# A change to a kernel

A Trainium2 kernel in raw Bass for eight cores. Each change is traced through the code before it is run; then its result is given, and at the end why.

## The inputs

From the reference program:

~~~python
kernel_name = 'mk_recurrent_d1_jaxref_1024_5ef590'
def setup_inputs(seed: int = 0):
    np.random.seed(seed)
    _w = jnp.asarray
    def _L0_attn_setup():
        import jax, jax.numpy as jnp
        import numpy as np
        B, L, D = (32, 2048, 1024)
        key = jax.random.key(seed)
        ks = jax.random.split(key, 6)
        x = jax.random.normal(ks[0], (B, L, D), dtype=jnp.float32)
        lam0 = jax.random.uniform(ks[1], (D,), minval=0.7, maxval=0.9, dtype=jnp.float32)
        lambda_log = jnp.log(lam0)
        gamma = jnp.ones((D,), dtype=jnp.float32)
        scale = 1.0 / np.sqrt(D)
        W_in = jax.random.normal(ks[2], (D, D), dtype=jnp.float32) * scale
        b_in = jnp.zeros((D,), dtype=jnp.float32)
        W_out = jax.random.normal(ks[3], (D, D), dtype=jnp.float32) * scale
        b_out = jnp.zeros((D,), dtype=jnp.float32)
        return {'x': x, 'lambda_log': lambda_log, 'gamma': gamma, 'W_in': W_in, 'b_in': b_in, 'W_out': W_out, 'b_out': b_out}
    _L0_attn_in = _L0_attn_setup()
    def _L0_ffn_setup():
        import jax, jax.numpy as jnp
        import numpy as np
        DIM = 1024
        HIDDEN = 3072
        SCALE = 1.0 / 127.0
        def _dequant(w_int, dtype):
            return w_int.astype(dtype) * jnp.asarray(SCALE, dtype)
        key = jax.random.key(seed)
        k_x, k_g, k_u, k_d = jax.random.split(key, 4)
        x = jax.random.normal(k_x, (4, 2048, DIM), dtype=jnp.float32)
        w_gate = jax.random.randint(k_g, (HIDDEN, DIM), -127, 128, dtype=jnp.int32)
        w_up = jax.random.randint(k_u, (HIDDEN, DIM), -127, 128, dtype=jnp.int32)
        w_down = jax.random.randint(k_d, (DIM, HIDDEN), -127, 128, dtype=jnp.int32)
        return {'x': x, 'w_gate': w_gate, 'w_up': w_up, 'w_down': w_down}
    _L0_ffn_in = _L0_ffn_setup()
    _d = {
        "L0_attn_x": _L0_attn_in["x"],
        "L0_attn_lambda_log": _L0_attn_in["lambda_log"],
        "L0_attn_gamma": _L0_attn_in["gamma"],
        "L0_attn_W_in": _L0_attn_in["W_in"],
        "L0_attn_b_in": _L0_attn_in["b_in"],
        "L0_attn_W_out": _L0_attn_in["W_out"],
        "L0_attn_b_out": _L0_attn_in["b_out"],
        "L0_ffn_w_gate": _L0_ffn_in["w_gate"],
        "L0_ffn_w_up": _L0_ffn_in["w_up"],
        "L0_ffn_w_down": _L0_ffn_in["w_down"],
    }
    _x0 = _d["L0_attn_x"]
    _d["L0_attn_x"] = jax.random.normal(jax.random.fold_in(jax.random.key(seed), 1), (2, 16384, 1024), dtype=_x0.dtype)
    del _x0
    return _d
~~~

## The kernel

This version passes the check below. Lines that stand in the diff are not repeated here, as marked.

~~~python
import contextlib
import numpy as np
import ml_dtypes
import concourse.bass as bass
# ... lines 5 to 10 stand in the diff
D = 1024
H = 3072
T = 512
NT = 8
NK = D // 128
NHC = H // 128
# ... lines 17 to 49 stand in the diff
    s_sb = sb("s_sb", [128, 4 * D], BF16)
# ... lines 51 to 485 stand in the diff
        def _(eng):
            tensor_prog(eng)
        @block.vector
        def _(eng):
            vector_prog(eng)
        @block.scalar
        def _(eng):
            scalar_prog(eng)
        @block.sync
        def _(eng):
            sync_prog(eng)
        @block.gpsimd
        def _(eng):
            gpsimd_prog(eng)
    ctx.close()
    return nc
def make_in_maps(inputs):
    x = np.ascontiguousarray(np.asarray(inputs["L0_attn_x"], dtype=np.float32))
    lam_log = np.asarray(inputs["L0_attn_lambda_log"], dtype=np.float32)
    gamma = np.asarray(inputs["L0_attn_gamma"], dtype=np.float32)
    w_in = np.asarray(inputs["L0_attn_W_in"], dtype=np.float32)
    b_in = np.asarray(inputs["L0_attn_b_in"], dtype=np.float32)
    w_out = np.asarray(inputs["L0_attn_W_out"], dtype=np.float32)
    b_out = np.asarray(inputs["L0_attn_b_out"], dtype=np.float32)
# ... lines 510 to 530 stand in the diff
    for core in range(8):
        b, q = core // 4, core % 4
        own = x[b, q * 4096:(q + 1) * 4096, :]
        if q > 0:
            warm = x[b, q * 4096 - WARM: q * 4096, :]
            mask = np.ones((128, 1), dtype=np.float32)
        else:
            warm = x[b, 0:WARM, :]
            mask = np.zeros((128, 1), dtype=np.float32)
        m = dict(shared)
        m["xe"] = np.ascontiguousarray(np.concatenate([warm, own], axis=0))
        m["mask"] = mask
        in_maps.append(m)
    return in_maps
def kernel(**inputs):
    nc = build_nc()
    in_maps = make_in_maps(inputs)
    res = run_bass_kernel_spmd(nc, in_maps, core_ids=list(range(8)))
    out = np.empty((2, 16384, D), dtype=np.float32)
    for core in range(8):
        b, q = core // 4, core % 4
        out[b, q * 4096:(q + 1) * 4096, :] = res.results[core]["out"]
    return out
~~~

## The check

Each version is built for the chip and then run in the instruction-level simulator with its race detector on. The run must end, and the outputs must be finite and agree with the reference within bounds. A version can fail by a data race, a semaphore race, a deadlock, NaN or inf, wrong values, a read of memory that it has not written, or a refusal by the build. The simulator fills memory that was never written with NaN and refuses most reads of bytes that still belong to an earlier tile.

## Change 1, to the kernel above

~~~diff
--- before.py
+++ after.py
@@ -5,6 +5,7 @@
 import concourse.mybir as mybir
 from concourse.bass_utils import run_bass_kernel_spmd
 F32 = mybir.dt.float32
+F16 = mybir.dt.float16
 BF16 = mybir.dt.bfloat16
 AF = mybir.ActivationFunctionType
 ALU = mybir.AluOpType
@@ -17,33 +18,36 @@
 NGU = H // 256
 WARM = 256
 QINV = 1.0 / 127.0
-NSETUP_A = 16 * 3
-NSETUP_S = 16 * 5
+NRING = 3
+NSETUP = 16 * 7
+BORD = (2, 3, 0, 1, 4, 5, 6, 7)
+C_WTR = 12
+C_WIN = 16
 def build_nc():
     nc = bass.Bass("TRN2", target_bir_lowering=False)
     di = lambda name, sh, dt=F32: nc.dram_tensor(name, sh, dt, kind="ExternalInput").ap()
     xe = di("xe", [NT * T + WARM, D])
-    win_t = di("win_t", [D, D])
-    wout_t = di("wout_t", [D, D])
-    wgu_t = di("wgu_t", [D, 2 * H], BF16)
-    wd_t = di("wd_t", [H, D], BF16)
+    win_t = di("win_t", [128, NK * D])
+    wout_t = di("wout_t", [128, NK * D])
+    wgu_t = di("wgu_t", [NGU * 128, NK * 512], F16)
+    wd_t = di("wd_t", [128, NHC * D], BF16)
     ll_h = di("ll", [128, NK])
     gam_h = di("gam", [128, NK])
     bin_h = di("bin", [128, NK])
     bout_h = di("bout", [1, D])
     mask_h = di("mask", [128, 1])
-    ident_h = di("ident", [128, 128])
-    ones_h = di("ones1", [1, 128], BF16)
+    ident_h = di("ident", [128, 128], F16)
+    eps_h = di("epsv", [128, 1])
     out_h = nc.dram_tensor("out", [NT * T, D], F32, kind="ExternalOutput").ap()
     ctx = contextlib.ExitStack()
     sb = lambda name, sh, dt: ctx.enter_context(nc.sbuf_tensor(name, sh, dt))
     winT = sb("winT", [128, NK * D], BF16)
     woutT = sb("woutT", [128, NK * D], BF16)
-    wgubuf = [sb(f"wgubuf{i}", [128, NK * 512], BF16) for i in range(2)]
+    wgubuf = [sb(f"wgubuf{i}", [128, NK * 512], F16) for i in range(NRING)]
     wdfull = sb("wdfull", [128, NHC * D], BF16)
     xbuf = [sb(f"xbuf{i}", [128, 4 * D], F32) for i in range(2)]
-    xnb = sb("xnb", [128, 4 * D], F32)
-    xnbT = sb("xnbT", [128, NK * T], BF16)
+    xnb = sb("xnb", [128, 4 * D], F16)
+    xnbT = sb("xnbT", [128, NK * T], F16)
     guT = sb("guT", [128, NK * T], BF16)
     hTb = guT
     carry = sb("carry", [128, NK], F32)
@@ -51,435 +55,483 @@
     hbT = sb("hbT", [128, NHC * T], BF16)
     siluT = [sb(f"siluT{i}", [128, T], BF16) for i in range(2)]
     gslab = [sb(f"gslab{i}", [128, T], BF16) for i in range(4)]
+    boutb = sb("boutb", [128, D], F32)
     stats = sb("stats", [128, 48], F32)
-    mv = sb("mv", [128, 8], F32)
-    sq4 = sb("sq4", [128, 4], F32)
-    rstd4 = sb("rstd4", [128, 4], F32)
-    negmr4 = sb("negmr4", [128, 4], F32)
+    statw = sb("statw", [128, 24], F32)
+    mv = sb("mv", [128, 12], F32)
+    sq6 = sb("sq6", [128, 6], F32)
+    rstd6 = sb("rstd6", [128, 6], F32)
+    negmr6 = sb("negmr6", [128, 6], F32)
     lam_sb = sb("lam_sb", [128, NK], F32)
     ll_sb = sb("ll_sb", [128, NK], F32)
     gam_sb = sb("gam_sb", [128, NK], F32)
     bin_sb = sb("bin_sb", [128, NK], F32)
     bgam_sb = sb("bgam_sb", [128, NK], F32)
-    bout_sb = sb("bout_sb", [1, D], F32)
-    bout_bf = sb("bout_bf", [1, D], BF16)
     mask_sb = sb("mask_sb", [128, 1], F32)
-    ident_sb = sb("ident_sb", [128, 128], F32)
-    ones_sb = sb("ones_sb", [1, 128], BF16)
-    eps_h = di_eps = nc.dram_tensor("epsv", [128, 1], F32,
-                                    kind="ExternalInput").ap()
+    ident_sb = sb("ident_sb", [128, 128], F16)
     eps_sb = sb("eps_sb", [128, 1], F32)
     dummy_sb = sb("dummy_sb", [128, 1], F32)
+    xw = xbuf[0]
+    xnw = xbuf[0][:, 2 * D:3 * D].bitcast(F16)
+    xnwT = s_sb[:, 0:NK * WARM].bitcast(F16)
+    guw = s_sb[:, NK * WARM:2 * NK * WARM]
     pb = [ctx.enter_context(nc.psum_tensor(f"pb{i}", [128, 512], F32))
           for i in range(8)]
+    pbh = [p[:, :].bitcast(F16) for p in pb]
     sem = lambda name: ctx.enter_context(nc.semaphore(name))
-    s_xw0, s_xw1, s_x1 = sem("s_xw0"), sem("s_xw1"), sem("s_x1")
+    s_x1 = [sem(f"s_x1_{j}") for j in range(4)]
+    s_xw = sem("s_xw")
     s_x = [sem("s_x_even"), sem("s_x_odd")]
-    s_seta, s_sets = sem("s_seta"), sem("s_sets")
+    s_set, s_bout = sem("s_set"), sem("s_bout")
     s_win, s_wout, s_wd = sem("s_win"), sem("s_wout"), sem("s_wd")
-    s_wgu = [sem("s_wgu0"), sem("s_wgu1")]
+    s_wgu = [sem(f"s_wgu{i}") for i in range(NRING)]
     s_out = [sem("s_out_even"), sem("s_out_odd")]
+    s_fin = sem("s_fin")
     s_tr, s_u, s_gate, s_up = sem("s_tr"), sem("s_u"), sem("s_gate"), sem("s_up")
     s_s, s_down = sem("s_s"), sem("s_down")
-    s_sqrt, s_ln, s_bout = sem("s_sqrt"), sem("s_ln"), sem("s_bout")
-    s_lam = sem("s_lam")
+    s_aggr, s_sqrt, s_rstd, s_ln = sem("s_aggr"), sem("s_sqrt"), sem("s_rstd"), sem("s_ln")
+    s_lam, s_bgam, s_r = sem("s_lam"), sem("s_bgam"), sem("s_r")
     s_tev_a, s_tev_v = sem("s_tev_a"), sem("s_tev_v")
     s_gu, s_gsilu, s_dsilu = sem("s_gu"), sem("s_gsilu"), sem("s_dsilu")
-    s_aggr, s_rstd, s_bgam = sem("s_aggr"), sem("s_rstd"), sem("s_bgam")
     s_scan, s_carry, s_h, s_sev = sem("s_scan"), sem("s_carry"), sem("s_h"), sem("s_sev")
-    s_comb_v, s_comb_p = sem("s_comb_v"), sem("s_comb_p")
-    DORD = (1, 0, 2, 3)
-    BORD = (2, 3, 0, 1, 4, 5, 6, 7)
-    n_tr = lambda k, kc: 8 * k + kc + 1
+    s_comb, s_comb_v = sem("s_comb"), sem("s_comb_v")
+    n_tr = lambda k, q: q + 1 if k == 1 else 5 + q if k == 0 else 4 * k - 1 + q
+    n_tev = lambda k, i: i + 1 if k == 1 else 3 if k == 0 else 2 * k + i
+    n_ln = lambda k, j: j + 1 if k == 1 else 5 + j if k == 0 else 4 * k - 1 + j
+    n_stat = lambda k, j: j + 1 if k == 1 else 5 if k == 0 else 4 + k
     n_u = lambda k, ec: 8 * k + ec + 1
     n_c = lambda k, c: NHC * (k - 1) + c + 1
     n_s = lambda k, b: 8 * (k - 1) + b + 1
-    n_down = lambda k, m: 4 * (k - 1) + DORD.index(m) + 1
-    n_ln = lambda k: 2 + 4 * k
-    n_tev = lambda k, kc: 4 * k + kc // 2 + 1
-    n_dsilu = lambda k, b: 8 * (k - 1) + BORD.index(b) + 1
-    s_tev = lambda kc: s_tev_v if kc % 2 else s_tev_a
+    n_r = lambda k, m: 4 * (k - 1) + m + 1
+    n_b = lambda k, b: 8 * (k - 1) + BORD.index(b) + 1
+    n_carry = lambda k: k + 1
     def width(k):
         return WARM if k == 0 else T
-    def blocks(k):
-        return 2 if k == 0 else 4
     def wait_x(eng, k):
         if k == 0:
-            eng.wait_ge(s_xw1, 16)
-        elif k == 1:
-            eng.wait_ge(s_x1, 16)
-        else:
+            eng.wait_ge(s_xw, 16)
+        elif k >= 2:
             eng.wait_ge(s_x[k % 2], 16 * (k // 2))
-    def wait_tev(eng, k, kc):
-        eng.wait_ge(s_tev(kc), n_tev(k, kc))
-    def wait_comb(eng, k, b):
-        eng.wait_ge(s_comb_p, 8 * (k - 1) + BORD.index(b) + 1)
     def x_src(k):
         r0 = WARM + (k - 1) * T
         return xe[r0:r0 + T, :].rearrange("(j p) c -> p j c", p=128)
     def x_dst(k):
         return xbuf[k % 2][:, :].rearrange("p (j c) -> p j c", c=D)
     def tensor_prog(eng):
-        eng.wait_ge(s_seta, NSETUP_A)
-        eng.wait_ge(s_sets, NSETUP_S)
-        for k in range(NT + 1):
+        def transpose_first():
+            for j in range(4):
+                eng.wait_ge(s_ln, n_ln(1, j))
+                for kc in range(NK):
+                    ins = eng.transpose(
+                        pbh[kc // 2][:, (kc % 2) * T + j * 128:(kc % 2) * T + (j + 1) * 128],
+                        xnb[:, j * D + kc * 128:j * D + (kc + 1) * 128],
+                        ident_sb[:, :])
+                    if j == 3 and kc % 2 == 1:
+                        ins.then_inc(s_tr, 1)
+        def transpose_warm():
+            eng.wait_ge(s_ln, n_ln(0, 1))
+            for kc in range(NK):
+                for j in range(2):
+                    ins = eng.transpose(
+                        pbh[kc // 4][:, (kc % 4) * WARM + j * 128:(kc % 4) * WARM + (j + 1) * 128],
+                        xnw[:, j * D + kc * 128:j * D + (kc + 1) * 128],
+                        ident_sb[:, :])
+                if kc % 4 == 3:
+                    ins.then_inc(s_tr, 1)
+        def transpose(k):
+            eng.wait_ge(s_ln, n_ln(k, 3))
+            for kc in range(NK):
+                if kc == 0:
+                    eng.wait_ge(s_dsilu, n_b(k - 1, 1))
+                    eng.wait_ge(s_up, n_c(k - 1, NHC - 1))
+                for j in range(4):
+                    ins = eng.transpose(
+                        pbh[kc // 2][:, (kc % 2) * T + j * 128:(kc % 2) * T + (j + 1) * 128],
+                        xnb[:, j * D + kc * 128:j * D + (kc + 1) * 128],
+                        ident_sb[:, :])
+                if kc % 2 == 1:
+                    ins.then_inc(s_tr, 1)
+        def project_in(k):
             tw = width(k)
-            jw = blocks(k)
-            eng.wait_ge(s_ln, n_ln(k))
-            if k == 1:
-                eng.wait_ge(s_gu, n_u(0, 7))
-            for kc in range(NK):
-                if kc >= 4:
-                    wait_tev(eng, k, kc - 4)
-                elif k >= 2:
-                    eng.wait_ge(s_dsilu, n_dsilu(k - 1, kc))
-                for j in range(jw):
-                    ins = eng.transpose(
-                        pb[kc % 4][:, j * 128:(j + 1) * 128],
-                        xnb[:, j * D + kc * 128: j * D + kc * 128 + 128],
-                        ident_sb[:, :])
-                ins.then_inc(s_tr, 1)
             if k == 0:
                 eng.wait_ge(s_win, 16)
             for ec in range(NK):
-                if ec == 0:
-                    wait_tev(eng, k, 4)
-                elif ec == 1:
-                    wait_tev(eng, k, 5)
-                else:
+                if ec >= 2:
                     eng.wait_ge(s_gu, n_u(k, ec - 2))
+                elif k == 1:
+                    eng.wait_ge(s_gu, n_u(0, 6 + ec))
                 for kc in range(NK):
-                    if ec == 0:
-                        wait_tev(eng, k, kc)
+                    if ec == 0 and k == 0 and kc % 4 == 0:
+                        eng.wait_ge(s_tev_v if kc else s_tev_a, n_tev(0, 0))
+                    if ec == 0 and k >= 2 and kc % 2 == 0:
+                        eng.wait_ge(s_tev_v if kc % 4 else s_tev_a, n_tev(k, kc // 4))
+                    rhs = (xnwT[:, kc * WARM:(kc + 1) * WARM] if k == 0
+                           else xnbT[:, kc * T:(kc + 1) * T])
                     ins = eng.matmul(
                         pb[ec % 2][:, 0:tw],
-                        winT[:, kc * D + ec * 128: kc * D + ec * 128 + 128],
-                        xnbT[:, kc * T: kc * T + tw],
-                        start=(kc == 0), stop=(kc == NK - 1))
+                        winT[:, kc * D + ec * 128:kc * D + ec * 128 + 128],
+                        rhs, start=(kc == 0), stop=(kc == NK - 1))
                 ins.then_inc(s_u, 1)
-            if k == 0:
-                continue
-            for g in range(NGU):
-                G = (k - 1) * NGU + g
-                eng.wait_ge(s_wgu[G % 2], 16 * (G // 2 + 1))
-                for cc in range(2):
-                    c = 2 * g + cc
-                    gb = 2 + 2 * (c % 2)
-                    ub = 3 + 2 * (c % 2)
-                    if c >= 2:
-                        eng.wait_ge(s_gsilu, n_c(k, c - 2))
-                        eng.wait_ge(s_h, n_c(k, c - 2))
-                    elif k >= 2:
-                        eng.wait_ge(s_dsilu, n_dsilu(k - 1, 3 if c == 0 else 5))
-                    for kc in range(NK):
-                        ins = eng.matmul(
-                            pb[gb][:, 0:512],
-                            wgubuf[G % 2][:, kc * 512 + cc * 128: kc * 512 + cc * 128 + 128],
-                            xnbT[:, kc * T:(kc + 1) * T],
-                            start=(kc == 0), stop=(kc == NK - 1))
-                    ins.then_inc(s_gate, 1)
-                    for kc in range(NK):
-                        ins = eng.matmul(
-                            pb[ub][:, 0:512],
-                            wgubuf[G % 2][:, kc * 512 + 256 + cc * 128: kc * 512 + 256 + cc * 128 + 128],
-                            xnbT[:, kc * T:(kc + 1) * T],
-                            start=(kc == 0), stop=(kc == NK - 1))
-                    ins.then_inc(s_up, 1)
+        def gate_up(k, c):
+            g, cc = c // 2, c % 2
+            G = (k - 1) * NGU + g
+            gb = 2 + 2 * cc
+            if cc == 0:
+                eng.wait_ge(s_wgu[G % NRING], 16 * (G // NRING + 1))
+            if c >= 2:
+                eng.wait_ge(s_gsilu, n_c(k, c - 2))
+            elif k >= 2:
+                eng.wait_ge(s_dsilu, n_b(k - 1, 3 if c == 0 else 5))
+            for kc in range(NK):
+                if k == 1 and c == 0 and kc % 2 == 0:
+                    eng.wait_ge(s_tev_v if kc % 4 else s_tev_a, n_tev(1, kc // 4))
+                ins = eng.matmul(
+                    pb[gb][:, 0:512],
+                    wgubuf[G % NRING][:, kc * 512 + cc * 128:kc * 512 + cc * 128 + 128],
+                    xnbT[:, kc * T:(kc + 1) * T],
+                    start=(kc == 0), stop=(kc == NK - 1))
+            ins.then_inc(s_gate, 1)
+            if c >= 2:
+                eng.wait_ge(s_h, n_c(k, c - 2))
+            for kc in range(NK):
+                ins = eng.matmul(
+                    pb[gb + 1][:, 0:512],
+                    wgubuf[G % NRING][:, kc * 512 + 256 + cc * 128:kc * 512 + 256 + cc * 128 + 128],
+                    xnbT[:, kc * T:(kc + 1) * T],
+                    start=(kc == 0), stop=(kc == NK - 1))
+            ins.then_inc(s_up, 1)
+        def project_out(k):
             if k == 1:
                 eng.wait_ge(s_wout, 16)
-            eng.wait_ge(s_scan, n_u(k, 7))
-            eng.wait_ge(s_gu, n_u(k, NK - 1))
+            eng.wait_ge(s_gu, n_u(k, 7))
             for b in range(8):
                 m, n = b // 2, b % 2
                 if b >= 2:
                     eng.wait_ge(s_sev, n_s(k, b - 2))
-                eng.matmul(
-                    pb[b % 2][:, 0:512], ones_sb[0:1, :],
-                    bout_bf[0:1, n * 512:(n + 1) * 512],
-                    start=True, stop=False)
                 for kc in range(NK):
+                    if b == 0:
+                        eng.wait_ge(s_scan, n_u(k, kc))
                     ins = eng.matmul(
                         pb[b % 2][:, 0:512],
-                        hTb[:, kc * T + m * 128: kc * T + m * 128 + 128],
-                        woutT[:, kc * D + n * 512: kc * D + n * 512 + 512],
-                        start=False, stop=(kc == NK - 1))
+                        hTb[:, kc * T + m * 128:kc * T + m * 128 + 128],
+                        woutT[:, kc * D + n * 512:kc * D + n * 512 + 512],
+                        start=(kc == 0), stop=(kc == NK - 1))
                 ins.then_inc(s_s, 1)
-            eng.wait_ge(s_h, n_c(k, NHC - 1))
-            eng.wait_ge(s_gsilu, n_c(k, NHC - 1))
-            eng.wait_ge(s_wd, 64 * k)
-            for m in DORD:
-                if m == 0:
-                    eng.wait_ge(s_sev, n_s(k, 7))
-                if k >= 2:
-                    eng.wait_ge(s_dsilu, n_dsilu(k - 1, 2 * m + 1))
-                for c in range(NHC):
-                    for n in range(2):
-                        ins = eng.matmul(
-                            pb[2 * m + n][:, 0:512],
-                            hbT[:, c * T + m * 128: c * T + m * 128 + 128],
-                            wdfull[:, c * D + n * 512: c * D + n * 512 + 512],
-                            start=(c == 0), stop=(c == NHC - 1))
-                ins.then_inc(s_down, 1)
+        def down(k, b):
+            m, n = b // 2, b % 2
+            if k >= 2:
+                eng.wait_ge(s_dsilu, n_b(k - 1, b))
+            if b < 2:
+                eng.wait_ge(s_sev, n_s(k, 6 + b))
+            for c in range(NHC):
+                if k == 1 and c % 6 == 0 and b == BORD[0]:
+                    eng.wait_ge(s_wd, 16 * (c // 6 + 1))
+                if b == BORD[0] and c == 0:
+                    eng.wait_ge(s_h, n_c(k, NHC - 1))
+                ins = eng.matmul(
+                    pb[b][:, 0:512],
+                    hbT[:, c * T + m * 128:c * T + m * 128 + 128],
+                    wdfull[:, c * D + n * 512:c * D + n * 512 + 512],
+                    start=(c == 0), stop=(c == NHC - 1))
+            ins.then_inc(s_down, 1)
+        eng.wait_ge(s_set, NSETUP)
+        transpose_first()
+        for k in range(1, NT + 1):
+            if k >= 2:
+                project_in(k)
+            for c in range(NHC):
+                if k == 1 and c == C_WTR:
+                    transpose_warm()
+                if k == 1 and c == C_WIN:
+                    project_in(0)
+                    project_in(1)
+                gate_up(k, c)
+            project_out(k)
+            for b in BORD:
+                if b == 6 and k < NT:
+                    transpose(k + 1)
+                down(k, b)
     def scalar_prog(eng):
-        def sqrt(k):
-            if k == 0:
-                eng.wait_ge(s_seta, NSETUP_A)
-            eng.wait_ge(s_aggr, n_ln(k))
-            if k >= 1:
-                eng.wait_ge(s_rstd, k)
-            eng.drain()
-            nj = blocks(k)
-            eng.activation(sq4[:, 0:nj], mv[:, 1:2 * nj:2], AF.Sqrt,
+        def sqrt(k, j, w):
+            eng.wait_ge(s_aggr, n_stat(k, j))
+            if k >= 2:
+                eng.wait_ge(s_rstd, n_stat(k, j) - 1)
+            a = 4 if k == 0 else j
+            eng.activation(sq6[:, a:a + w], mv[:, 2 * a + 1:2 * (a + w):2], AF.Sqrt,
                            bias=eps_sb[:, 0:1]).then_inc(s_sqrt, 1)
-        def ln_apply(k):
-            p = k % 2
-            eng.wait_ge(s_rstd, k + 1)
-            wait_x(eng, k)
-            if k == 0:
-                eng.wait_ge(s_xw0, 16)
-            if k >= 2:
-                eng.wait_ge(s_sev, n_s(k - 1, 7))
-            elif k == 1:
-                eng.wait_ge(s_tr, n_tr(0, 7))
-            for j in range(blocks(k)):
-                eng.activation(
-                    xnb[:, j * D:(j + 1) * D], xbuf[p][:, j * D:(j + 1) * D],
-                    AF.Identity, bias=negmr4[:, j:j + 1],
-                    scale=rstd4[:, j:j + 1]).then_inc(s_ln, 1)
-            eng.activation(dummy_sb[:, :], eps_sb[:, :], AF.Silu)
-        def down_silu(k, bs):
-            for b in bs:
-                eng.wait_ge(s_down, n_down(k, b // 2))
-                if b >= 4:
-                    wait_comb(eng, k, b - 4)
-                    if k == NT and b % 2:
-                        eng.wait_ge(s_comb_v, (3, 1, 5, 7).index(b - 4) + 1)
-                elif k >= 2:
-                    wait_comb(eng, k - 1, 4 + b)
-                eng.activation(gslab[b % 4][:, :], pb[b][:, 0:512], AF.Silu,
-                               scale=QINV).then_inc(s_dsilu, 1)
-        sqrt(0)
-        ln_apply(0)
-        eng.wait_ge(s_seta, NSETUP_A)
-        eng.activation(lam_sb[:, :], ll_sb[:, :], AF.Exp).then_inc(s_lam, 1)
-        eng.wait_ge(s_sets, NSETUP_S)
-        eng.copy(bout_bf[:, :], bout_sb[:, :]).then_inc(s_bout, 1)
-        eng.drain()
-        for k in range(NT + 1):
+        def ln_apply(k, j):
+            eng.wait_ge(s_rstd, n_stat(k, j))
+            if k == 1:
+                eng.wait_ge(s_x1[j], 16)
+            else:
+                wait_x(eng, k)
+            if k >= 2:
+                eng.wait_ge(s_sev, n_s(k - 1, 2 * j + 1))
+            a = 4 + j if k == 0 else j
+            dst = xnw if k == 0 else xnb
+            eng.activation(
+                dst[:, j * D:(j + 1) * D], xbuf[k % 2][:, j * D:(j + 1) * D],
+                AF.Identity, bias=negmr6[:, a:a + 1],
+                scale=rstd6[:, a:a + 1]).then_inc(s_ln, 1)
+        def tr_evict(k):
+            for q in (0, 2):
+                eng.wait_ge(s_tr, n_tr(k, q))
+                eng.copy(xnbT[:, q * D:(q + 1) * D], pbh[q][:, :]).then_inc(s_tev_a, 1)
+        def gu(k):
             tw = width(k)
             if k >= 2:
-                eng.wait_ge(s_up, n_c(k - 1, NHC - 1))
-            elif k == 1:
-                eng.wait_ge(s_u, n_u(0, 7))
-            if k == 0:
-                sqrt(1)
-            for kc in range(0, NK, 2):
-                eng.wait_ge(s_tr, n_tr(k, kc))
-                eng.copy(xnbT[:, kc * T: kc * T + tw],
-                         pb[kc % 4][:, 0:tw]).then_inc(s_tev_a, 1)
-            if k >= 2:
-                down_silu(k - 1, (4, 5, 6, 7))
-            if k == 0:
-                ln_apply(1)
-                eng.wait_ge(s_bgam, 1)
-            if k >= 1:
-                eng.wait_ge(s_carry, k)
-            if k >= 2:
+                eng.wait_ge(s_carry, n_carry(k - 1))
                 eng.wait_ge(s_s, n_s(k - 1, 7))
+            dst = guw if k == 0 else guT
             for ec in range(NK):
                 eng.wait_ge(s_u, n_u(k, ec))
                 eng.activation(
-                    guT[:, ec * T: ec * T + tw], pb[ec % 2][:, 0:tw],
+                    dst[:, ec * tw:(ec + 1) * tw], pb[ec % 2][:, 0:tw],
                     AF.Identity, bias=bgam_sb[:, ec:ec + 1],
                     scale=gam_sb[:, ec:ec + 1]).then_inc(s_gu, 1)
-            if k == 0:
-                continue
+        def gate_silu(k, c):
+            eng.wait_ge(s_gate, n_c(k, c))
+            if c >= 2:
+                eng.wait_ge(s_h, n_c(k, c - 2))
+            eng.activation(
+                siluT[c % 2][:, :], pb[2 + 2 * (c % 2)][:, 0:512],
+                AF.Silu, scale=QINV).then_inc(s_gsilu, 1)
+        def down_silu(k, b):
+            i = BORD.index(b)
+            eng.wait_ge(s_down, n_b(k, b))
+            if k >= 2 or i >= 4:
+                eng.wait_ge(s_comb, n_b(k, b) - 4)
+            if k == NT and b == 7:
+                for h in range(2):
+                    eng.activation(gslab[i % 4][:, h * 256:(h + 1) * 256],
+                                   pb[b][:, h * 256:(h + 1) * 256], AF.Silu,
+                                   scale=QINV).then_inc(s_dsilu, 1)
+                return
+            eng.activation(gslab[i % 4][:, :], pb[b][:, 0:512], AF.Silu,
+                           scale=QINV).then_inc(s_dsilu, 1)
+        for src, dst in ((eps_h, eps_sb), (ident_h, ident_sb), (ll_h, ll_sb),
+                         (gam_h, gam_sb), (bin_h, bin_sb), (mask_h, mask_sb),
+                         ):
+            eng.dma_start(dst[:, :], src[:, :]).then_inc(s_set, 16)
+        eng.dma_start(boutb[:, :], bout_h[0:1, :].to_broadcast([128, D])).then_inc(s_set, 16)
+        eng.wait_ge(s_set, NSETUP)
+        eng.activation(lam_sb[:, :], ll_sb[:, :], AF.Exp).then_inc(s_lam, 1)
+        for j in range(4):
+            sqrt(1, j, 1)
+            ln_apply(1, j)
+        eng.activation(dummy_sb[:, :], eps_sb[:, :], AF.Silu)
+        tr_evict(1)
+        for k in range(1, NT + 1):
+            if k >= 2:
+                gu(k)
             for c in range(NHC):
-                eng.wait_ge(s_gate, n_c(k, c))
-                if c >= 2:
-                    eng.wait_ge(s_h, n_c(k, c - 2))
-                eng.activation(
-                    siluT[c % 2][:, :], pb[2 + 2 * (c % 2)][:, 0:512],
-                    AF.Silu, scale=QINV).then_inc(s_gsilu, 1)
+                if k == 1 and c == C_WTR:
+                    eng.wait_ge(s_tr, n_tr(0, 0))
+                    eng.copy(xnwT[:, 0:D], pbh[0][:, :]).then_inc(s_tev_a, 1)
+                if k == 1 and c == C_WIN:
+                    eng.wait_ge(s_bgam, 1)
+                    gu(0)
+                    gu(1)
+                gate_silu(k, c)
+                if k == 1 and c == 6:
+                    sqrt(0, 0, 2)
+                if k == 1 and c == 8:
+                    ln_apply(0, 0)
+                    ln_apply(0, 1)
             if k < NT:
-                sqrt(k + 1)
-                ln_apply(k + 1)
-            down_silu(k, (2, 3, 0, 1))
-            if k == NT:
-                down_silu(k, (4, 5, 6, 7))
+                sqrt(k + 1, 0, 4)
+                for j in range(4):
+                    ln_apply(k + 1, j)
+            eng.activation(dummy_sb[:, :], eps_sb[:, :], AF.Silu)
+            for b in BORD:
+                if b == 6 and k < NT:
+                    tr_evict(k + 1)
+                down_silu(k, b)
     def vector_prog(eng):
-        def ln_stats(k):
-            p = k % 2
-            if k == 0:
-                eng.wait_ge(s_xw0, 16)
-            else:
-                wait_x(eng, k)
+        def bn(k, j):
+            st = statw if k == 0 else stats
+            for h in range(2):
+                eng.bn_stats(
+                    st[:, j * 12 + 6 * h:j * 12 + 6 * h + 6],
+                    xbuf[k % 2][:, j * D + 512 * h:j * D + 512 * h + 512])
+        def aggr(k, j, w):
+            st = statw if k == 0 else stats
+            a = 4 if k == 0 else j
             eng.drain()
-            nj = blocks(k)
-            for j in range(nj):
-                if k == 0 and j == 1:
-                    eng.wait_ge(s_xw1, 16)
-                for h in range(2):
-                    eng.bn_stats(
-                        stats[:, j * 12 + 6 * h: j * 12 + 6 * h + 6],
-                        xbuf[p][:, j * D + 512 * h: j * D + 512 * h + 512])
-            eng.drain()
-            for j in range(nj):
-                eng.bn_aggr(mv[:, 2 * j:2 * j + 2],
-                            stats[:, j * 12:(j + 1) * 12]).then_inc(s_aggr, 1)
-            eng.wait_ge(s_sqrt, k + 1)
-            eng.reciprocal(rstd4[:, 0:nj], sq4[:, 0:nj])
+            for i in range(w):
+                ins = eng.bn_aggr(mv[:, 2 * (a + i):2 * (a + i) + 2],
+                                  st[:, (j + i) * 12:(j + i + 1) * 12])
+            ins.then_inc(s_aggr, 1)
+        def rstd(k, j, w):
+            a = 4 if k == 0 else j
+            eng.wait_ge(s_sqrt, n_stat(k, j))
+            eng.reciprocal(rstd6[:, a:a + w], sq6[:, a:a + w])
             eng.drain()
             eng.scalar_tensor_tensor(
-                negmr4[:, 0:nj], mv[:, 0:2 * nj:2], -1.0, rstd4[:, 0:nj],
-                ALU.mult, ALU.mult).then_inc(s_rstd, 1)
-        def scan(k, ec, tw):
+                negmr6[:, a:a + w], mv[:, 2 * a:2 * (a + w):2], -1.0,
+                rstd6[:, a:a + w], ALU.mult, ALU.mult).then_inc(s_rstd, 1)
+        def tr_evict(k):
+            for q in (1, 3):
+                eng.wait_ge(s_tr, n_tr(k, q))
+                eng.tensor_copy(xnbT[:, q * D:(q + 1) * D], pbh[q][:, :]).then_inc(s_tev_v, 1)
+        def scan(k, ec):
+            tw = width(k)
+            buf = guw if k == 0 else guT
             eng.wait_ge(s_gu, n_u(k, ec))
             init = 0.0 if k == 0 else carry[:, ec:ec + 1]
             eng.tensor_tensor_scan(
-                hTb[:, ec * T: ec * T + tw],
+                buf[:, ec * tw:(ec + 1) * tw],
                 lam_sb[:, ec:ec + 1].broadcast_to([128, tw]),
-                guT[:, ec * T: ec * T + tw],
+                buf[:, ec * tw:(ec + 1) * tw],
                 init, ALU.mult, ALU.add).then_inc(s_scan, 1)
-        def save_carry(k, tw):
+        def save_carry(k):
+            tw = width(k)
+            buf = guw if k == 0 else guT[:, :]
+            last = buf.rearrange("p (e t) -> p e t", t=tw)[:, :, tw - 1]
             eng.drain()
-            for ec in range(NK):
-                ins = eng.tensor_copy(carry[:, ec:ec + 1],
-                                      hTb[:, ec * T + tw - 1: ec * T + tw])
-            ins.then_inc(s_carry, 1)
-        for k in range(NT + 1):
-            tw = width(k)
             if k == 0:
-                ln_stats(0)
-                eng.wait_ge(s_sets, NSETUP_S)
-                eng.tensor_mul(bgam_sb[:, :], bin_sb[:, :],
-                               gam_sb[:, :]).then_inc(s_bgam, 1)
+                eng.tensor_scalar_mul(carry[:, :], last, mask_sb[:, 0:1]).then_inc(s_carry, 1)
+            else:
+                eng.tensor_copy(carry[:, :], last).then_inc(s_carry, 1)
+            eng.drain()
+        def hidden(k, c):
+            eng.wait_ge(s_up, n_c(k, c))
+            eng.wait_ge(s_gsilu, n_c(k, c))
+            eng.scalar_tensor_tensor(
+                hbT[:, c * T:(c + 1) * T], pb[3 + 2 * (c % 2)][:, 0:512],
+                QINV, siluT[c % 2][:, :], ALU.mult, ALU.mult).then_inc(s_h, 1)
+        def s_evict(k, b):
+            m, n = b // 2, b % 2
+            eng.wait_ge(s_s, n_s(k, b))
+            eng.wait_ge(s_r, n_r(k, m))
+            eng.tensor_tensor(
+                s_sb[:, m * D + n * 512:m * D + n * 512 + 512],
+                pb[b % 2][:, 0:512],
+                xnb[:, m * D + n * 512:m * D + n * 512 + 512],
+                ALU.add).then_inc(s_sev, 1)
+        eng.wait_ge(s_set, NSETUP)
+        eng.tensor_mul(bgam_sb[:, :], bin_sb[:, :], gam_sb[:, :]).then_inc(s_bgam, 1)
+        for j in range(4):
+            eng.wait_ge(s_x1[j], 16)
+            bn(1, j)
+            aggr(1, j, 1)
+            rstd(1, j, 1)
+        tr_evict(1)
+        for k in range(1, NT + 1):
+            for c in range(NHC):
+                if k == 1 and c == C_WTR:
+                    eng.wait_ge(s_tr, n_tr(0, 1))
+                    eng.tensor_copy(xnwT[:, D:2 * D], pbh[1][:, :]).then_inc(s_tev_v, 1)
+                if k == 1 and c == C_WIN:
+                    eng.wait_ge(s_lam, 1)
+                    for ec in range(NK):
+                        scan(0, ec)
+                    save_carry(0)
+                if k >= 2 and c == 0:
+                    eng.wait_ge(s_down, n_b(k - 1, 7))
+                hidden(k, c)
+                if k == 1 and c == 5:
+                    wait_x(eng, 0)
+                    bn(0, 0)
+                    bn(0, 1)
+                    aggr(0, 0, 2)
+                if k == 1 and c == 7:
+                    rstd(0, 0, 2)
+                if k == 1 and c >= C_WIN:
+                    scan(1, c - C_WIN)
+                elif k >= 2 and c % 3 == 1:
+                    scan(k, c // 3)
+                if k < NT and 17 <= c < 21:
+                    if c == 17:
+                        wait_x(eng, k + 1)
+                    bn(k + 1, c - 17)
+                if k < NT and c == 22:
+                    aggr(k + 1, 0, 4)
+            save_carry(k)
+            if k >= 2:
+                eng.wait_ge(s_comb, n_b(k - 1, 7))
+            else:
+                eng.wait_ge(s_u, n_u(0, 7))
+            for b in range(8):
+                if b == 2 and k < NT:
+                    rstd(k + 1, 0, 4)
+                s_evict(k, b)
+            if k < NT:
+                tr_evict(k + 1)
+            else:
+                eng.wait_ge(s_dsilu, n_b(k, 7) + 1)
+                blk = slice(3 * D + 768, 3 * D + 1024)
+                eng.tensor_mul(gslab[3][:, 256:512], gslab[3][:, 256:512], s_sb[:, blk])
                 eng.drain()
-                ln_stats(1)
-            elif k == 1:
-                eng.wait_ge(s_u, n_u(0, 7))
-            else:
-                eng.wait_ge(s_up, n_c(k - 1, NHC - 1))
-            for kc in range(1, NK, 2):
-                eng.wait_ge(s_tr, n_tr(k, kc))
-                eng.tensor_copy(xnbT[:, kc * T: kc * T + tw],
-                                pb[kc % 4][:, 0:tw]).then_inc(s_tev_v, 1)
+                eng.tensor_add(xbuf[k % 2][:, blk], xbuf[k % 2][:, blk],
+                               gslab[3][:, 256:512]).then_inc(s_comb_v, 1)
+    def sync_prog(eng):
+        for j in range(4):
+            r0 = WARM + j * 128
+            eng.dma_start(xbuf[1][:, j * D:(j + 1) * D],
+                          xe[r0:r0 + 128, :]).then_inc(s_x1[j], 16)
+        for G in range(NT * NGU):
+            if G >= NRING:
+                eng.wait_ge(s_up, 2 * (G - NRING) + 2)
+            g = G % NGU
+            eng.dma_start(wgubuf[G % NRING][:, :],
+                          wgu_t[g * 128:(g + 1) * 128, :]).then_inc(s_wgu[G % NRING], 16)
+        p = NT % 2
+        rows = slice((NT - 1) * T + 384, NT * T)
+        eng.wait_ge(s_comb, n_b(NT, 6))
+        eng.dma_start(out_h[rows, 0:512], xbuf[p][:, 3 * D:3 * D + 512]).then_inc(s_fin, 16)
+        eng.wait_ge(s_comb, n_b(NT, 7))
+        eng.wait_ge(s_comb_v, 1)
+        eng.dma_start(out_h[rows, 512:1024], xbuf[p][:, 3 * D + 512:4 * D]).then_inc(s_fin, 16)
+        eng.wait_ge(s_fin, 32)
+    def gpsimd_prog(eng):
+        def residual(k):
+            for m in range(4):
+                if m == 0:
+                    eng.wait_ge(s_tr, n_tr(k, 3))
+                blk = slice(m * D, (m + 1) * D)
+                eng.tensor_add(xnb[:, blk], xnb[:, blk], boutb[:, :]).then_inc(s_r, 1)
+        def combine(k, b):
+            p = k % 2
+            m, n = b // 2, b % 2
+            i = BORD.index(b)
+            w = 256 if k == NT and b == 7 else 512
+            blk = slice(m * D + n * 512, m * D + n * 512 + w)
+            eng.wait_ge(s_dsilu, n_b(k, b))
+            eng.tensor_mul(gslab[i % 4][:, 0:w], gslab[i % 4][:, 0:w], s_sb[:, blk])
             eng.drain()
-            if k >= 2:
-                eng.wait_ge(s_s, n_s(k - 1, 7))
-            if k == 0:
-                eng.wait_ge(s_lam, 1)
-                for ec in range(NK):
-                    scan(0, ec, tw)
-                save_carry(0, tw)
-                eng.drain()
-                eng.tensor_scalar_mul(carry[:, :], carry[:, :], mask_sb[:, 0:1])
-                eng.drain()
-                continue
-            if k >= 2:
-                eng.wait_ge(s_down, n_down(k - 1, 3))
-            for c in range(NHC):
-                eng.wait_ge(s_up, n_c(k, c))
-                eng.wait_ge(s_gsilu, n_c(k, c))
-                eng.scalar_tensor_tensor(
-                    hbT[:, c * T:(c + 1) * T], pb[3 + 2 * (c % 2)][:, 0:512],
-                    QINV, siluT[c % 2][:, :], ALU.mult, ALU.mult).then_inc(s_h, 1)
-                if c % 3 == 1:
-                    scan(k, c // 3, tw)
-            save_carry(k, tw)
+            eng.tensor_add(xbuf[p][:, blk], xbuf[p][:, blk],
+                           gslab[i % 4][:, 0:w]).then_inc(s_comb, 1)
             eng.drain()
-            if k >= 2:
-                wait_comb(eng, k - 1, 7)
-            if k == 1:
-                eng.wait_ge(s_ln, n_ln(1))
-            for b in range(8):
-                m, n = b // 2, b % 2
-                eng.wait_ge(s_s, n_s(k, b))
-                eng.tensor_tensor(
-                    s_sb[:, m * D + n * 512: m * D + n * 512 + 512],
-                    pb[b % 2][:, 0:512],
-                    xnb[:, m * D + n * 512: m * D + n * 512 + 512],
-                    ALU.add).then_inc(s_sev, 1)
-            if k < NT:
-                ln_stats(k + 1)
-            else:
-                for b in (3, 1, 5, 7):
-                    m, n = b // 2, b % 2
-                    eng.wait_ge(s_dsilu, n_dsilu(k, b))
-                    eng.tensor_mul(
-                        gslab[b % 4][:, :], gslab[b % 4][:, :],
-                        s_sb[:, m * D + n * 512: m * D + n * 512 + 512])
-                    eng.drain()
-                    eng.tensor_add(
-                        xbuf[k % 2][:, m * D + n * 512: m * D + n * 512 + 512],
-                        xbuf[k % 2][:, m * D + n * 512: m * D + n * 512 + 512],
-                        gslab[b % 4][:, :]).then_inc(s_comb_v, 1)
-                    eng.drain()
-    def sync_prog(eng):
-        def x0_half(half, s_half):
-            eng.dma_start(xbuf[0][:, half * D:(half + 1) * D],
-                          xe[half * 128:(half + 1) * 128, :]).then_inc(s_half, 16)
-        x0_half(0, s_xw0)
-        for src, dst in ((eps_h, eps_sb), (ll_h, ll_sb), (ident_h, ident_sb)):
-            eng.dma_start(dst[:, :], src[:, :]).then_inc(s_seta, 16)
-        x0_half(1, s_xw1)
-        eng.dma_start(x_dst(1), x_src(1)).then_inc(s_x1, 16)
-        for src, dst in ((gam_h, gam_sb), (bin_h, bin_sb), (bout_h, bout_sb),
-                         (mask_h, mask_sb), (ones_h, ones_sb)):
-            eng.dma_start(dst[:, :], src[:, :]).then_inc(s_sets, 16)
-        for k in range(1, NT + 1):
-            for g in range(NGU):
-                G = (k - 1) * NGU + g
-                if G >= 2:
-                    eng.wait_ge(s_up, 2 * (G - 2) + 2)
-                src = wgu_t[:, g * 512:(g + 1) * 512].rearrange(
-                    "(kc p) h -> p kc h", p=128)
-                dst = wgubuf[G % 2][:, :].rearrange("p (kc h) -> p kc h", h=512)
-                eng.dma_start(dst, src).then_inc(s_wgu[G % 2], 16)
-    def gpsimd_prog(eng):
-        def wd_load():
-            for g in range(4):
-                src = wd_t[g * 768:(g + 1) * 768, :].rearrange(
-                    "(c p) d2 -> p c d2", p=128)
-                dst = wdfull[:, g * 6 * D:(g + 1) * 6 * D].rearrange(
-                    "p (c d2) -> p c d2", d2=D)
-                eng.dma_start(dst, src).then_inc(s_wd, 16)
-        eng.dma_start(winT[:, :].rearrange("p (kc e) -> p kc e", e=D),
-                      win_t.rearrange("(kc p) e -> p kc e", p=128)).then_inc(s_win, 16)
-        eng.wait_ge(s_win, 16)
-        eng.dma_start(woutT[:, :].rearrange("p (kc e) -> p kc e", e=D),
-                      wout_t.rearrange("(kc p) e -> p kc e", p=128)).then_inc(s_wout, 16)
-        wd_load()
-        eng.wait_ge(s_ln, n_ln(0))
-        eng.wait_ge(s_rstd, 1)
+        for j in range(4):
+            eng.wait_ge(s_x1[j], 16)
+        eng.dma_start(xw[:, 0:2 * D].rearrange("p (j c) -> p j c", c=D),
+                      xe[0:WARM, :].rearrange("(j p) c -> p j c", p=128)).then_inc(s_xw, 16)
+        eng.dma_start(winT[:, :], win_t[:, :]).then_inc(s_win, 16)
+        eng.wait_ge(s_set, NSETUP)
+        residual(1)
+        eng.wait_ge(s_tr, n_tr(0, 1))
         eng.dma_start(x_dst(2), x_src(2)).then_inc(s_x[0], 16)
+        eng.dma_start(woutT[:, :], wout_t[:, :]).then_inc(s_wout, 16)
+        for g in range(4):
+            eng.wait_ge(s_up, n_c(1, C_WIN + g))
+            eng.dma_start(wdfull[:, g * 6 * D:(g + 1) * 6 * D],
+                          wd_t[:, g * 6 * D:(g + 1) * 6 * D]).then_inc(s_wd, 16)
         for k in range(1, NT + 1):
             p = k % 2
-            for b in (BORD if k < NT else (2, 0, 4, 6)):
+            if k >= 2:
+                residual(k)
+            for b in BORD:
                 m, n = b // 2, b % 2
-                blk = slice(m * D + n * 512, m * D + n * 512 + 512)
-                eng.wait_ge(s_dsilu, n_dsilu(k, b))
-                eng.tensor_mul(gslab[b % 4][:, :], gslab[b % 4][:, :], s_sb[:, blk])
-                eng.drain()
-                ins = eng.tensor_add(xbuf[p][:, blk], xbuf[p][:, blk], gslab[b % 4][:, :])
-                if k < NT:
-                    ins.then_inc(s_comb_p, 1)
-                else:
-                    ins.then_inc(s_comb_p, 2)
-                eng.drain()
-                if b % 2 == 1 or k == NT:
-                    if k == NT:
-                        eng.wait_ge(s_comb_v, (3, 1, 5, 7).index(b + 1) + 1)
+                combine(k, b)
+                if n == 1 and not (k == NT and m == 3):
                     eng.dma_start(
-                        out_h[(k - 1) * T + m * 128: (k - 1) * T + m * 128 + 128, :],
+                        out_h[(k - 1) * T + m * 128:(k - 1) * T + m * 128 + 128, :],
                         xbuf[p][:, m * D:(m + 1) * D]).then_inc(s_out[p], 16)
-                    if m == 0 and k < NT:
-                        eng.wait_ge(s_down, n_down(k, 3))
-                        wd_load()
             if k + 2 <= NT:
                 eng.wait_ge(s_out[p], 64 * ((k + 1) // 2))
                 eng.dma_start(x_dst(k + 2), x_src(k + 2)).then_inc(s_x[p], 16)
-        eng.wait_ge(s_out[0], 64 * (NT // 2))
+        eng.wait_ge(s_out[0], 64 * (NT // 2) - 16)
         eng.wait_ge(s_out[1], 64 * (NT // 2))
     with nc.Block() as block:
         @block.tensor
@@ -510,21 +562,23 @@
     wg = np.asarray(inputs["L0_ffn_w_gate"])
     wu = np.asarray(inputs["L0_ffn_w_up"])
     wd = np.asarray(inputs["L0_ffn_w_down"])
-    bf = ml_dtypes.bfloat16
+    def rows_of_partitions(w):
+        n = w.shape[0] // 128
+        return np.ascontiguousarray(
+            w.reshape(n, 128, w.shape[1]).transpose(1, 0, 2).reshape(128, -1))
+    gu = np.concatenate([wg.T.reshape(NK, 128, NGU, 256),
+                         wu.T.reshape(NK, 128, NGU, 256)], axis=3)
+    gu = gu.transpose(2, 1, 0, 3).reshape(NGU * 128, NK * 512)
     shared = {
-        "win_t": np.ascontiguousarray(w_in.T),
-        "wout_t": np.ascontiguousarray(w_out.T),
-        "wgu_t": np.ascontiguousarray(np.concatenate(
-            [np.ascontiguousarray(wg.T).reshape(D, NGU, 256),
-             np.ascontiguousarray(wu.T).reshape(D, NGU, 256)],
-            axis=2).reshape(D, 2 * H)).astype(bf),
-        "wd_t": np.ascontiguousarray(wd.T).astype(bf),
+        "win_t": rows_of_partitions(w_in.T),
+        "wout_t": rows_of_partitions(w_out.T),
+        "wgu_t": np.ascontiguousarray(gu).astype(np.float16),
+        "wd_t": rows_of_partitions(wd.T).astype(ml_dtypes.bfloat16),
         "ll": np.ascontiguousarray(lam_log.reshape(NK, 128).T),
         "gam": np.ascontiguousarray(gamma.reshape(NK, 128).T),
         "bin": np.ascontiguousarray(b_in.reshape(NK, 128).T),
         "bout": np.ascontiguousarray(b_out.reshape(1, D)),
-        "ident": np.eye(128, dtype=np.float32),
-        "ones1": np.ones((1, 128), dtype=bf),
+        "ident": np.eye(128, dtype=np.float16),
         "epsv": np.full((128, 1), 1e-5, dtype=np.float32),
     }
     in_maps = []
~~~

### Trace

1. Hunks in order.
 - Constants and tensors: `NRING = 3`, one `s_set`, new `BORD`, `C_WTR`, `C_WIN`. `xnb`, `xnbT`, `wgubuf` and `ident_sb` become F16. `boutb`, `statw` and the six-wide statistics are added. Aliases are `xnw` in `xbuf[0]`, `xnwT` and `guw` in `s_sb`, and `pbh` as F16 views of the banks.
 - Semaphores: four `s_x1`, plus `s_xw`, `s_fin`, `s_r`, `s_comb`. The counters `n_tr`, `n_tev`, `n_ln`, `n_stat`, `n_b` are rewritten.
 - Tensor program: tile 1 goes first, with `transpose_first`. The warm tile and `project_in(0)`, `project_in(1)` move inside the gate loop of k=1, at c=12 and c=16.
 - Scalar and vector: evictions go per bank (q 0 and 2 on scalar, 1 and 3 on vector), and the bias moves to `residual` on gpsimd.
 - Sync and gpsimd: three-slot weight ring and a split final store.
 - Host: weights are laid out by partition.

2. Does SBUF still fit? `winT` and `woutT` take 32768 bytes, the ring 24576, `wdfull` 49152, `xbuf` 32768. `xnb`, `xnbT`, `guT` and `s_sb` take 32768, `hbT` 24576, `siluT` 2048, `gslab` 4096, `boutb` 4096. That is 206848, and the small tensors add about 0.9 KB. The Trainium skill gives about 208 KiB usable, 212992 bytes, so roughly 5 KiB remain.

3. Are the F16 transposes legal? `pbh[kc // 2][...]` takes F16 output from F16 `xnb` and `ident_sb`. The Trainium skill's PSUM page says a transpose writes the input dtype uncast. Each 128-column run starts on an even element, so each pair fills an aligned word. `winT` in BF16 against `xnbT` in F16 is a mixed pair of 16-bit types; the Trainium skill does not say anything against or for it, so some doubt remains.

4. Statistics of tile 1. For j=0, `aggr(1,0,1)` raises `s_aggr` to 1. `sqrt` reads `mv[:, 1:2:2]`, one element, and raises `s_sqrt` to 1. `rstd` waits `n_stat(1,0)` = 1, and `ln_apply` waits `s_rstd` 1. For j=3 the counts are 4. The warm tile uses `a = 4` with count 5, and `mv[:, 9:12:2]` gives columns 9 and 11. Tile 2 has count 6. The drains between `bn_stats` and `bn_aggr`, and between `reciprocal` and its reader, remain. The counters agree.

5. Transposes of tile 1. `transpose_first` fills banks 0 to 3 with kc 2q and 2q+1, at `(kc % 2) * T`. At j=3 the odd kc increment `s_tr` to 1, 2, 3, 4 for banks 0, 1, 2, 3. Scalar runs `for q in (0, 2)`: it waits `s_tr` 1, copies `pbh[0]` into `xnbT[:, 0:1024]` and makes `s_tev_a` 1. It then waits `s_tr` 3, copies `pbh[2]` into `xnbT[:, 2048:3072]` and makes `s_tev_a` 2. Vector does banks 1 and 3 likewise with `s_tev_v`.

6. What does the tensor engine do next? With k=1 there is no `project_in` ahead, so c=0 runs `gate_up(1, 0)`. There g=0, cc=0, and `gb = 2 + 2 * cc` is 2. It waits `s_wgu[0] >= 16`, a weight DMA. Neither `if c >= 2` nor `elif k >= 2` applies. At kc=0 it waits `s_tev_a >= n_tev(1, 0)`, which is 1. Then the matmul writes `pb[2][:, 0:512]` with `start=True`.

7. Is the scalar read of bank 2 finished by then? A value of 1 on `s_tev_a` comes from the copy of bank 0 only. The copy of bank 2 is the next scalar instruction and brings 2. The tensor engine waits for 2 only at kc=4 (`kc // 4` = 1). At kc=2 the wait is `s_tev_v >= 1`, which concerns bank 1. So the matmuls for kc=0 to 3 write bank 2 with nothing ordering them after `eng.copy(xnbT[:, 2 * D:3 * D], pbh[2][:, :])`.

8. Could another wait close it? `s_set` was met at the start, `s_ln` concerns `xnb`, and `s_wgu[0]` is raised by a sync DMA that waits on nothing for G=0. Tensor queue order covers only its own transposes. Scalar queue order puts the bank 2 read after the signal, so it does not help the matmul. No line closes it. The copy is 1024 elements per partition and starts just after the signal that releases the matmul, so overlap is natural once the weights have landed. The Trainium skill's PSUM page also makes two engines in one bank and quadrant a collision, and the transposed values of kc 4 and 5 can be lost.

9. Is the same pattern safe elsewhere? The up matmul of c=0 writes bank 3 after kc=6 waited `s_tev_v >= 2`, so its eviction is done. For k>=2, `project_in` first writes bank 0 after `s_tev_a >= n_tev(k, 0)`, exactly the eviction of bank 0, and all four evictions are awaited before bank 2 is used. In the warm tile, bank 0 follows `s_tev_a >= 3` and bank 1 is written at ec=1, after `s_tev_v >= 3`. Only k=1, c=0 lacks the order.

10. Remaining places, briefly.
 - `transpose(k)` waits `n_b(k-1, 1)`: index 3 in `BORD`, so four silus free banks 2, 3, 0 and 1.
 - `xnw` is overwritten by `x_dst(2)` only after `s_tr >= 6`, when the warm transposes are complete.
 - `residual(1)` waits `s_tr >= 4` before changing `xnb`.
 - The ring reload for G=3 waits `s_up >= 2`, the last reader of slot 0.
 - `s_evict` at k=1 waits `s_u >= n_u(0, 7)` before overwriting `xnwT`; `guw` in the same tensor is read by the warm scans, earlier on the vector queue and followed by a drain.
 - The last block is split: gpsimd covers 256 columns, vector the other 256 after `n_b(k, 7) + 1`, and sync waits for both.

11. Could the waits form a cycle at the tile boundary? `rstd(k+1)` at b=2 needs `sqrt(k+1)`, which follows `gate_silu` on scalar and `aggr` at c=22. `ln_apply(k+1, 0)` needs only `s_sev` of block 1, which vector has issued before `rstd`. The chain moves forward.

12. Weighing: the unordered write of bank 2 against the scalar eviction is fixed by the wait values and is met at the first gate matmul, before any later tile. Wrong `xnbT` values would be a consequence, but the access conflict comes first. The mixed matmul dtypes are the small remaining chance of an earlier refusal. The forecast is a data race on `pb[2]`.

Verdict before the run: it fails with a data race (chance of passing: 7 in 100).

### Result

The version failed with a data race.

~~~text
PsumBankConflict: PSUM bank conflict (core 0): PE WRITE(pb2) and the earlier Activation READ(pb2) both use PSUM bank 2, partitions 0-31, and nothing orders them: the earlier instruction is Activation instruction #19 and engine PE is only synchronized with Activation instructions through #18.
Prior Instruction I-8005 : ACT TensorCopy out=[dt.float16@xnbT_set+2048:[[4096, 128], [1, 1024]]] in=[dt.float16@pb2_set:[[1024, 128], [1, 1024]]]  update:S[s_tev_a]++1
Current Instruction I-85 :  PE Matmult out=[dt.float32@pb2_set:[[512, 128], [1, 512]]] in=[dt.float16@xnbT_set:[[4096, 128], [1, 512]], dt.float16@wgubuf0_set:[[4096, 128], [1, 128]]] start_tensor_calc=True stop_tensor_calc=False tile_size=(128, 128) tile_position=(0, 0) 
~~~

## Trying a fix

Step 7 found it: Activation #19 reads `pb2`, PE is synchronized only through #18, `s_tev_a` at 1. The gate matmul must wait for 2 first. Separately, `s_wd >= 16` can count increments of later loads in flight; the patch gives each load its own semaphore.

~~~diff
--- before.py
+++ after.py
@@ -84,5 +84,6 @@
     s_x = [sem("s_x_even"), sem("s_x_odd")]
     s_set, s_bout = sem("s_set"), sem("s_bout")
-    s_win, s_wout, s_wd = sem("s_win"), sem("s_wout"), sem("s_wd")
+    s_win, s_wout = sem("s_win"), sem("s_wout")
+    s_wd = [sem(f"s_wd{g}") for g in range(4)]
     s_wgu = [sem(f"s_wgu{i}") for i in range(NRING)]
     s_out = [sem("s_out_even"), sem("s_out_odd")]
@@ -183,4 +184,6 @@
             elif k >= 2:
                 eng.wait_ge(s_dsilu, n_b(k - 1, 3 if c == 0 else 5))
+            elif c == 0:
+                eng.wait_ge(s_tev_a, n_tev(1, 1))
             for kc in range(NK):
                 if k == 1 and c == 0 and kc % 2 == 0:
@@ -226,5 +229,5 @@
             for c in range(NHC):
                 if k == 1 and c % 6 == 0 and b == BORD[0]:
-                    eng.wait_ge(s_wd, 16 * (c // 6 + 1))
+                    eng.wait_ge(s_wd[c // 6], 16)
                 if b == BORD[0] and c == 0:
                     eng.wait_ge(s_h, n_c(k, NHC - 1))
@@ -517,5 +520,5 @@
             eng.wait_ge(s_up, n_c(1, C_WIN + g))
             eng.dma_start(wdfull[:, g * 6 * D:(g + 1) * 6 * D],
-                          wd_t[:, g * 6 * D:(g + 1) * 6 * D]).then_inc(s_wd, 16)
+                          wd_t[:, g * 6 * D:(g + 1) * 6 * D]).then_inc(s_wd[g], 16)
         for k in range(1, NT + 1):
             p = k % 2
~~~

Count 2 on `s_tev_a` follows the read of bank 2, and all transposes it needs are already issued, so no cycle arises. Bank 3 is covered by `s_tev_v >= 2`. The four `s_wd` semaphores each receive one load of 16 and are used only in tile 1, with three semaphores added. The mixed F16 and BF16 operands were built already, but their values and later hazards remain untested, so some risk stays. Chance of passing: 82 in 100.

The patched version passed the check.

The run confirms that the patched version passes the check; it was not run on a chip. The wait for 2 on `s_tev_a` cures the bank fault and gives up only the overlap of kc 0 to 3 with the bank 2 copy. The `s_wd` split follows from the code: loads ordered after neither the wait nor the counted increments could fill the count. No run tested that hunk alone, so it is not proven. No further place to mend shows.

## Why change 1 failed

A count releases only the accesses made up to that increment. In the changed gate loop the waits per kc guard the operand `xnbT`; the output bank needs its own eviction's count before its first write.

Before the change, the input projection of tile 1 ran ahead of the gates, and its ec=0 pass called `wait_tev(eng, k, kc)` for every kc.

A chip could be affected if the two accesses overlap, as step 8 says. Not run on a chip.

The trace in hindsight. Steps 7 and 8 decided it, and both hold.

Step 1 calls `BORD` new, but the diff only moves the same order out of `build_nc`. It also lists `n_stat` as rewritten, though the code before had no such counter. Step 11 is false in "needs only `s_sev` of block 1": `ln_apply(k+1, 0)` also waits for `s_rstd` ≥ `n_stat(k+1, 0)` and calls `wait_x`. The chain still moves forward.

The doubt in step 3 about F16 against BF16 operands is settled for the build and simulator, since the patched version keeps that pair and passed. The space total of step 2 recounts to 206848 bytes plus 868.

The `s_wd` waits, where four DMAs shared one semaphore, were not examined in the trace. The patch mends them, but no run reported them.

To carry over. When a reorder makes a matmul the first writer of a PSUM bank that another engine is still evicting, check the semaphore count for that bank's own eviction before the first write; waits placed per operand slice may reach that count too late.
